# A change to a kernel

A Trainium2 kernel in raw Bass. Each change is traced through the code before it is run; then its result is given, and at the end why.

## The inputs

From the reference program:

~~~python
kernel_name = 'mk_xattn_seq_d4_seqx_r4_0c6d8c'
~~~

The reference program's inputs, by name, type and shape:

~~~text
x: float32 [2, 1024, 256]
ctx_1024: float32 [2, 77, 256]
mask_1xS2_bf0: bool [1, 77]
L0_xattn_norm1_scale: float32 [256]
L0_xattn_norm2_scale: float32 [256]
L0_xattn_Wq: float32 [256, 256]
L0_xattn_bq: float32 [256]
L0_xattn_Wk: float32 [256, 256]
L0_xattn_bk: float32 [256]
L0_xattn_Wv: float32 [256, 256]
L0_xattn_bv: float32 [256]
L0_xattn_Wz: float32 [256, 256]
L0_xattn_bz: float32 [256]
L0_xattn_Wgz: float32 [256, 256]
L0_xattn_bgz: float32 [256]
L0_xattn_Wgh: float32 [256, 256]
L0_xattn_bgh: float32 [256]
L0_xattn_Wg1: float32 [256, 64]
L0_xattn_bg1: float32 [64]
L0_xattn_Wg2: float32 [64, 256]
L0_xattn_bg2: float32 [256]
L0_xattn_Wgc1: float32 [256, 64]
L0_xattn_bgc1: float32 [64]
L0_xattn_Wgc2: float32 [64, 256]
L0_xattn_bgc2: float32 [256]
L0_xattn_Awq: float32 [256, 256]
L0_xattn_abq: float32 [256]
L0_xattn_Awk: float32 [256, 256]
L0_xattn_abk: float32 [256]
L0_xattn_Awv: float32 [256, 256]
L0_xattn_abv: float32 [256]
L0_xattn_Awo: float32 [256, 256]
L0_xattn_abo: float32 [256]
L0_xattn_Wf1: float32 [256, 1024]
L0_xattn_bf1: float32 [1024]
L0_xattn_Wf2: float32 [1024, 256]
L0_xattn_bf2: float32 [256]
L1_xattn_norm1_w: float32 [256]
L1_xattn_norm1_b: float32 [256]
L1_xattn_norm2_w: float32 [256]
L1_xattn_norm2_b: float32 [256]
L1_xattn_norm3_w: float32 [256]
L1_xattn_norm3_b: float32 [256]
L1_xattn_gamma1: float32 [256]
L1_xattn_gamma2: float32 [256]
L1_xattn_fc1_w: float32 [4, 256]
L1_xattn_fc1_b: float32 [4]
L1_xattn_fc2_w: float32 [256, 4]
L1_xattn_fc2_b: float32 [256]
L2_xattn_Wq: float32 [256, 256]
L2_xattn_bq: float32 [256]
L2_xattn_Wk: float32 [256, 256]
L2_xattn_bk: float32 [256]
L2_xattn_Wv: float32 [256, 256]
L2_xattn_bv: float32 [256]
L2_xattn_Wo: float32 [256, 256]
L2_xattn_ln_gamma: float32 [256]
L2_xattn_ln_beta: float32 [256]
L3_xattn_m_norm_w: float32 [256]
L3_xattn_in_proj_w: float32 [256, 1288]
L3_xattn_conv_w: float32 [768, 4]
L3_xattn_conv_b: float32 [768]
L3_xattn_dt_bias: float32 [8]
L3_xattn_A_log: float32 [8]
L3_xattn_D_skip: float32 [8]
L3_xattn_gnorm_w: float32 [512]
L3_xattn_out_proj_w: float32 [512, 256]
L3_xattn_ca_ln_w: float32 [256]
L3_xattn_ca_ln_b: float32 [256]
L3_xattn_Wq: float32 [256, 256]
L3_xattn_Wk: float32 [256, 256]
L3_xattn_Wv: float32 [256, 256]
L3_xattn_Wo: float32 [256, 256]
~~~

## The kernel

This version passes the check below. Parts that the changes do not touch are left out, as marked.

~~~python
from contextlib import ExitStack
import numpy as np
import concourse.bass as bass
from concourse import mybir
F32 = mybir.dt.float32
BF16 = mybir.dt.bfloat16
I32 = mybir.dt.int32
U8 = mybir.dt.uint8
ALU = mybir.AluOpType
ACT = mybir.ActivationFunctionType
AX = mybir.AxisListType
P = 128
B, S, D, M = 2, 1024, 256, 77
DC = D // P
T = 512
J = S // T
SUB = T // P
SLOTS = 8
ROWC = -(-SLOTS * M // P)
HALF = 4 * M
DI, DS, HM, PD = 512, 128, 8, 64
XBC = (DI + 2 * DS) // P
TAPS = 4
SWEEPS_BF, SWEEPS_F = 2, 3
FALLBACK_TEST = ALU.is_lt
TOL = 2.0 ** -20
# ... lines 27 to 51 left out
CONST = {"ident": (0, 128), "mean": (128, 256), "last": (256, 384),
         "future": (396, 524), "ones": (524, 652), "eps6": (652, 653), "eps5": (653, 654), "neg": (660, 661), "sel": (661, 665), "half": (665, 667), "head": (667, 675), "row": (675, 678), "same": (678, 806), "copy": (806, 934)}
NCONST = 934
def constants():
    c = np.zeros((P, NCONST), np.float32)
    p = np.arange(P)
    def put(name, v):
        c[:, CONST[name][0]:CONST[name][1]] = v
    put("ident", np.eye(P))
    put("mean", 1.0 / D)
    put("last", (p == P - 1)[:, None] * np.ones(P))
    put("future", np.where(p[:, None] > p[None, :], -1e30, 0.0))
    put("ones", 1.0)
    put("eps6", 1e-6)
    put("eps5", 1e-5)
# ... lines 67 to 79 left out
def xattn_stack_kernel(nc, xT, ctxT, mask, maskc, vecs, m0, m1, m2, rows6, consts, outT):
    vcol, nvec, mats, sizes = layout()
    with ExitStack() as ctx:
        def sb(name, shape, dt=F32):
            return ctx.enter_context(nc.sbuf_tensor(name, shape, dt))
        sems = {}
        SHARED = (
# ... lines 87 to 127 left out
        before, home = {}, {}
# ... lines 129 to 133 left out
        STARTED = {"vector": ("opg", "x1", "x3", "y", "xh")}
# ... lines 135 to 137 left out
        def begin(eng, engine):
            for name in STARTED[engine]:
                eng.sem_inc(sem(name), 1)
        def sem(name):
            name = home.get(name, name)
            if name not in sems:
                sems[name] = ctx.enter_context(nc.semaphore(name))
            return sems[name]
        def after(name, n):
            return sem(name), n + before.get(name, 0)
        X = sb("X", [P, DC, B, S])
        CX = sb("CX", [P, DC, B * M])
        CN = sb("CN", [P, NCONST])
        VC = sb("VC", [P, nvec])
        WA = sb("WA", [P, sizes[0]])
        WB = sb("WB", [P, sizes[2]])
        KB = sb("KB", [P, B * S])
        VB = sb("VB", [P, B * 12 * P])
        KF = sb("KF", [P, 2, 2, B, M])
        VS = sb("VS", [M, 2, B, D])
        CB = sb("CB", [P, 32])
        MX = sb("MX", [P, B, 2, SLOTS])
        IR = sb("IR", [P, B * J, SUB])
        RS = sb("RS", [P, B, 2, SLOTS])
        ARENA = 26640
        AR = sb("AR", [P, ARENA])
        ps = ctx.enter_context(nc.psum_tensor("ps", [P, 8, 512], F32))
        def cn(name, rows=P):
            return CN[0:rows, CONST[name][0]:CONST[name][1]]
        def v(name, k=0):
            return VC[:, vcol[name][0] + k:vcol[name][0] + k + 1]
        def w(name, chunks):
            which, lo, hi = mats[name]
            return (WA, WA, WB)[which][:, lo:hi].rearrange("p (c n) -> p c n", c=chunks)
        class Carver:
            def __init__(self, at=0):
                self.at = at
            def take(self, *shape, parts=P):
                n = int(np.prod(shape))
                a = AR[0:parts, self.at:self.at + n]
                self.at += n
                assert self.at <= ARENA, self.at
                if len(shape) == 1:
                    return a
                names = "abcdef"[:len(shape)]
                pat = "p (" + " ".join(names) + ") -> p " + " ".join(names)
                return a.rearrange(pat, **{k: s for k, s in zip(names[:-1], shape[:-1])})
        c1 = Carver()
        XN = c1.take(DC, B, S)
        H = c1.take(DC, B, J, T + 1)
        lower = c1.at
        Z = c1.take(DC, B, S)
        ZG = c1.take(DC, B, S)
        OPG = c1.take(DC, B, S)
        sweeps_at = c1.at
        UG = [[c1.take(T) for _ in range(DC)] for _ in range(B)]
        GZ = [[c1.take(T) for _ in range(DC)] for _ in range(B)]
        AA = [[c1.take(T) for _ in range(DC)] for _ in range(B)]
        HB = VB[:, 0:DC * B * J * (T + 2) // 2].bitcast(BF16).rearrange(
            "p (c b j s) -> p c b j s", c=DC, b=B, j=J)
        WGB = KB[:, 0:DC * D // 2].bitcast(BF16).rearrange(
            "p (c n) -> p c n", c=DC)
        OKC = sb("OKC", [P, 8])
        TOT = sb("TOT", [1, 4])
        FLAG = sb("FLAG", [1, 4], I32)
        UX = sb("UX", [P, 4, DC, B])
        c1b = Carver(sweeps_at)
        SQ = [c1b.take(DC, T) for _ in range(B)]
        RT = [c1b.take(T) for _ in range(B)]
        GG = [c1b.take(T) for _ in range(B)]
        UNITS = range(B * J)
# ... lines 209 to 211 left out
        GB = [c1c.take(DC, T) for _ in range(B)]
        assert c1c.at <= lower
        c3 = Carver(lower)
        QS = [c3.take(DC, T) for _ in range(B)]
        PX = [c3.take(8 * T + 256) for _ in range(B)]
        PT = [a[:, 0:6 * T].rearrange("p (k t) -> p k t", k=6) for a in PX]
        ST = [c3.take(DC, T) for _ in range(B)]
        PF = [[a[:, 6 * T + k * ROWC * P:6 * T + (k + 1) * ROWC * P] for k in range(2)] for a in PX]
        PTX = [a[0:M, 0:8 * T].rearrange("m (s r t) -> m s r t", s=2, r=4) for a in PX]
        MXP = [VB[:, b * 1024:b * 1024 + T].rearrange("p (s n) -> p s n", s=SUB) for b in range(B)]
        MXT = [VB[:, b * 1024 + T:b * 1024 + 2 * T] for b in range(B)]
        PR = [[PF[b][k][:, 0:SLOTS * M].rearrange("p (h m) -> p h m", h=SLOTS) for k in range(2)] for b in range(B)]
        XC = [c3.take(DC, T) for _ in range(B)]
        RTB = [c3.take(T) for _ in range(B)]
        FH = [[QS[b][:, k, :] if k < 2 else PT[b][:, k - 2, :] for k in range(8)] for b in range(B)]
        KEPT = sb("KEPT", [P, DC * B * M + 2 * D + 2 * P + B * 32])
        NXS = KEPT[:, 0:DC * B * M].rearrange("p (c n) -> p c n", c=DC)
        ECA, ECB = (KEPT[:, DC * B * M + k * D:DC * B * M + (k + 1) * D] for k in range(2))
        G6, GS = (KEPT[:, DC * B * M + 2 * D + k * P:DC * B * M + 2 * D + (k + 1) * P] for k in range(2))
        NF = KEPT[0:M, DC * B * M + 2 * D + 2 * P:].rearrange("m (b n) -> m b n", b=B)
        c4 = Carver(DC * B * S)
        R6 = c4.take(5, D)
        CXC = c4.take(DC, B * M)
        CSQ = c4.take(DC, B * M)
        CRT = c4.take(B * M)
# ... lines 237 to 244 left out
        WU = c4r.take(T)
        VR = c4r.take(T)
        U6 = c4r.take(T)
        UTK = c4r.take(SUB, P)
        USR = c4r.take(B, S)
        YSR = c4r.take(B, S)
        MN = c4r.take(B, SUB * J)
        assert c4r.at <= lower
        PE1 = [PX[n][:, 0:8 * T] for n in range(2)]
        XE = [PX[1][:, mo * 4 * T:(mo + 1) * 4 * T] for mo in range(DC)]
        O6 = [QS[n // 2][:, n % 2, :] for n in range(2 * B)]
        RD = [XC[n // 2][:, n % 2, :] for n in range(2 * B)]
        FREE = (0, 1, 2, 4, 5, 6, 0, 1)
        GROUPS = ((0, 3), (3, 6), (6, 8))
# ... lines 259 to 261 left out
        PT1 = [a[0:M, 0, :] for a in XC1]
        c7 = Carver(0)
        XBW = XBC * (T + TAPS - 1)
        xb = [c7.take(XBW) for _ in range(B)]
        XB = [a.rearrange("p (c n) -> p c n", c=XBC) for a in xb]
        CV = [c7.take(XBC, T) for _ in range(B)]
        ZF = [c7.take(4, T) for _ in range(B)]
        ef = [c7.take(4 * T) for _ in range(B)]
        EF = [a.rearrange("p (c t) -> p c t", c=4) for a in ef]
        XN3 = [c7.take(DC, T) for _ in range(B)] + [KB[:, k * DC * T:(k + 1) * DC * T].rearrange("p (c t) -> p c t", c=DC) for k in range(B)]
        STATE = [c7.take(DI) for _ in range(B)]
        RN = [c7.take(T) for _ in range(B)]
        BT = [c7.take(P) for _ in range(B)]
        HIST = [c7.take(XBC, TAPS - 1) for _ in range(B)]
        IDB = c7.take(P // 2).bitcast(BF16)
        FUTB = c7.take(P // 2).bitcast(BF16)
        N8 = c7.take(HM * P // 2).bitcast(BF16).rearrange("p (h n) -> p h n", h=HM)
        SQ7 = [CV[q % B][:, 2 * (q // B):2 * (q // B) + 2, :] for q in UNITS]
        RT7 = [CV[q % B][:, 4 + q // B, :] for q in UNITS]
        DM = [xb[b][:, 0:1024].rearrange("p (h n) -> p h n", h=HM) for b in range(B)]
        DTX, WX, SE, YT = ([xb[b][:, k:k + 512] for b in range(B)] for k in (1024, 1536, 2048, 2560))
        LAM, ETR, DTR, LR = (ef[0][:, k * T:(k + 1) * T] for k in range(4))
        WR, RR = (ef[1][:, k * T:(k + 1) * T] for k in range(2))
        PARTL = [ef[1][:, 2 * T + k * T // 2:2 * T + (k + 1) * T // 2].bitcast(BF16) for k in range(3)]
        DTM, WM, EEN = (VB[:, k * T:(k + 1) * T].rearrange("p (s n) -> p s n", s=SUB) for k in range(3))
        LP = [VB[:, 3 * T + q * T // 2:3 * T + (q + 1) * T // 2].bitcast(BF16) for q in UNITS]
        D8 = VB[:, 5 * T:6 * T].bitcast(BF16).rearrange("p (h n) -> p h n", h=HM)
        TOT6 = sb("TOT6", [P, 2])
        MKU = sb("MKU", [P, -(-M // 4)], I32)
        MKC = sb("MKC", [P, 1], I32)
        ONE2 = sb("ONE2", [M, 2, 32])
        ONEP = {p: (CN[0:M, CONST["ones"][0]:CONST["ones"][0] + 32],) for p in ("a0", "a3")}
        ONEP["a2"] = (ONE2[:, 0, :], ONE2[:, 1, :])
        KEEP = sb("KEEP", [P, M])
        NEG3 = sb("NEG3", [P, HALF], BF16)
        ONESB = sb("ONESB", [P, P], BF16)
        class Chain:
            PER = 160
            def __init__(self, eng, name):
                self.eng, self.sem, self.base, self.n, self.j = eng, sem(name), 0, 0, 0
            def link(self, ins):
                self.n += 1
                ins.then_inc(self.sem, 1)
                self.eng.wait_ge(self.sem, self.j * self.PER + (self.base + self.n))
            def enter(self, j):
                self.base += self.n
                self.n, self.j = 0, j
            def turn(self):
                assert self.n < self.PER, self.n
                self.eng.sem_inc(self.sem, self.PER - self.n)
            def leave(self, trips):
                self.base += self.PER * trips
                self.n, self.j = 0, 0
        def mm(out, lhsT, rhs, first=True, last=True):
            return nc.tensor.matmul(out, lhsT, rhs, start=first, stop=last)
        def nk(j, per, k):
            return j * per + (k + 1)
        def n2(j, b):
            return nk(j, B, b)
        def tj(j):
            return bass.ds(j * T, T)
        def feat(w_, c, mo):
            return w_[:, c, mo * P:(mo + 1) * P]
        def bc(a, n, axis):
            a = a.unsqueeze(axis)
            shape = list(a.shape)
            shape[axis] = n
            return a.broadcast_to(shape)
        def bank(b, k):
            return ps[:, 4 * b + k, :]
        def bank1(q, k):
            return ps[:, 2 * q + k, :]
        def part_of(q):
            return q % B, slice(q // B * T, (q // B + 1) * T)
        def rows(q):
            return slice(32 * q, 32 * q + 32)
        BS = range(B)
        vidx = {"CQb": 0, "gcb": 2, "zgb": 3, "xob": 5, "q3b": 7, "A": 9, "negm": 10, "xb2": 11}
        def cb(name, k=0):
            return CB[:, vidx[name] + k:vidx[name] + k + 1]
        CQ = w("WqT", 2)
        CG = w("WkT", 2)
        NORMS = {"r1": 0, "r2": B * J, "l1": 2 * B * J, "x3": 3 * B * J, "r3": 4 * B * J, "l3": 5 * B * J}
        CENTRED = {"l1": 0, "x3": B * J, "l3": 2 * B * J}
        RT_OF = {"r1": RTR1, "r2": RTB, "l1": RT1, "x3": RTB, "r3": RT7, "l3": RTB}
        LAYER = {"a0": 0, "a2": 1, "a3": 2}
        SETS = {"a0": 0, "a2": 2 * B * J, "a3": 6 * B * J}
        CHUNKS = {"a0": 0, "a2": 4 * J, "a3": 8 * J}
        KEYS = {"a0": 0, "a2": 2, "a3": 6}
        PARTS = {"a0": 1, "a2": 2, "a3": 1}
        def norm_pe(pe, p, j, sq, mean, units=BS, at=bank, meanwhile=None):
            if mean:
                for b in units:
                    pe.wait_ge(*after("norm_sum", CENTRED[p] + n2(j, b)))
                    mm(at(b, 0), cn("mean"), sq[b][:, 0, :]).then_inc(sem("norm_mean"), 1)
            if meanwhile:
                meanwhile(0)
                meanwhile(1)
            for b in units:
                pe.wait_ge(*after("norm_sqs", NORMS[p] + n2(j, b)))
                mm(at(b, 1), cn("mean"), sq[b][:, 0, :]).then_inc(sem("norm_ms"), 1)
        def norm_act(act, p, j, src, sq, eps, mean, xc=None, units=BS, at=bank):
            for b in units:
                if mean:
                    act.wait_ge(*after("norm_xc", CENTRED[p] + n2(j, b)))
                nc.scalar.activation(sq[b][:, :, :], xc[b] if mean else src(b), ACT.Square).then_inc(sem("norm_sq"), 1)
            nc.scalar.preload_act_table_set("natural_log_exp_and_others")
            for b in units:
                rt = RT_OF[p][b]
                act.wait_ge(*after("norm_ms", NORMS[p] + n2(j, b)))
                nc.scalar.activation(rt, at(b, 1), ACT.Ln, bias=cn(eps)).then_inc(sem("norm_ln"), 1)
                act.wait_ge(*after("norm_ln", NORMS[p] + n2(j, b)))
                nc.scalar.activation(rt, rt, ACT.Exp, scale=-0.5).then_inc(sem("norm_rt"), 1)
        def norm_dve(dve, p, j, src, rt, out, mean, xc=None, sq=None, units=BS, at=bank):
            if mean:
                for b in units:
                    nc.vector.tensor_tensor(sq[b][:, 0, :], src(b)[:, 0], src(b)[:, 1], ALU.add).then_inc(sem("norm_sum"), 1)
                for b in units:
                    dve.wait_ge(*after("norm_mean", CENTRED[p] + n2(j, b)))
                    nc.vector.tensor_tensor(xc[b], src(b), bc(at(b, 0), DC, 1), ALU.subtract).then_inc(sem("norm_xc"), 1)
            for b in units:
                dve.wait_ge(*after("norm_sq", NORMS[p] + n2(j, b)))
                nc.vector.tensor_tensor(sq[b][:, 0], sq[b][:, 0], sq[b][:, 1], ALU.add).then_inc(sem("norm_sqs"), 1)
            for b in units:
                dve.wait_ge(*after("norm_rt", NORMS[p] + n2(j, b)))
                nc.vector.tensor_tensor(out(b), xc[b] if mean else src(b), bc(rt[b], DC, 1), ALU.mult).then_inc(sem("norm_xn"), 1)
        K_BANK, V_BANK = {"a0": 2, "a2": 6, "a3": 0}, {"a0": 6, "a2": 5, "a3": 2}
        def keys_pe(pe, p, wk):
            for g in range(2):
                for c in range(DC):
                    last = mm(ps[:, K_BANK[p] + g, 0:B * M], feat(wk, c, g), CX[:, c, :], c == 0, c == DC - 1)
                last.then_inc(sem("kv_kp"), 1)
        def values_pe(pe, p, wv):
            for b in BS:
                for c in range(DC):
                    last = mm(ps[0:M, V_BANK[p], b * D:(b + 1) * D], CX[:, c, b * M:(b + 1) * M], wv[:, c, :], c == 0, c == DC - 1)
            last.then_inc(sem("kv_vp"), 1)
        def prep_act(act, p):
            act.wait_ge(*after("kv_vp", LAYER[p] + 1))
            if PARTS[p] == 1:
                nc.scalar.activation(VS[:, 0, :, :].rearrange("m b n -> m (b n)"), ps[0:M, V_BANK[p], :], ACT.Copy).then_inc(sem("kv_vs"), 1)
                return
            act.wait_ge(*after("vz", 1))
            for k in range(2):
                half = slice(16 * k, 16 * k + 16)
                ins = nc.scalar.activation(VS[:, k, :, :].rearrange("m b (h n) -> m (b h) n", n=32)[:, :, half],
                                           ps[0:M, V_BANK[p], :].rearrange("m (h n) -> m h n", n=32)[:, :, half], ACT.Copy)
            ins.then_inc(sem("kv_vs"), 1)
        def prep_dve(dve, p, bias):
            for g in range(2):
                keys = ps[:, K_BANK[p] + g, 0:B * M]
                dve.wait_ge(*after("kv_kp", 2 * LAYER[p] + g + 1))
                if p == "a3":
                    nc.vector.scalar_tensor_tensor(out=KF[:, 0, g, :, :], in0=keys.rearrange("p (b m) -> p b m", b=B), scalar=32 ** -0.5,
                                                   in1=bc(KEEP[:, :], B, 1), op0=ALU.mult, op1=ALU.mult).then_inc(sem("kv_kb"), 1)
                for k in range(PARTS[p]) if p != "a3" else ():
                    nc.vector.tensor_scalar(KF[:, k, g, :, :].rearrange("p b m -> p (b m)"), keys, v(bias, g),
                                            32 ** -0.5 if PARTS[p] == 1 else cn("half")[:, k:k + 1], ALU.add, ALU.mult).then_inc(sem("kv_kb"), 1)
        def key_sets(p):
            return [(g, k) for g in range(DC) for k in range(PARTS[p])]
        def nset(p, j, i, b):
            return SETS[p] + nk(j, DC * PARTS[p] * B, i * B + b)
        def nchunk(p, j, g, b):
            return CHUNKS[p] + nk(j, DC * B, g * B + b)
        def nunit(p, j, b):
            return LAYER[p] * B * J + n2(j, b)
        def attn_pe(pe, p, j, masked=False):
            sets = key_sets(p)
            for i, (g, k) in enumerate(sets):
                for b in BS:
                    if i == 0:
                        pe.wait_ge(*after("att_q", CHUNKS[p] + nk(j, 4, 2 * b + 1)))
                    else:
                        pe.wait_ge(*after("att_mx", nset(p, j, i - 1, b)))
                    for r in range(4) if masked else ():
                        mm(bank(b, r)[:, 0:HALF], ONESB[32 * r:32 * r + 32, :], NEG3[32 * r:32 * r + 32, :], True, False)
                    for s in range(SUB):
                        for r in range(4):
                            row = slice(32 * r, 32 * r + 32)
                            last = mm(bank(b, r)[:, s * M:(s + 1) * M], QS[b][row, g, s * P:(s + 1) * P], KF[row, k, g, b, :], not masked, s == SUB - 1 or not masked)
                    last.then_inc(sem("att_p1"), 1)
            for b in BS:
                pe.wait_ge(*after("att_mx", nset(p, j, len(sets) - 1, b)))
                for s in range(SUB):
                    last = nc.tensor.transpose(bank(b, 0)[:, s * P:(s + 1) * P], MXP[b][:, s, :], cn("ident"))
                last.then_inc(sem("att_mt"), 1)
            for g in range(DC):
                for k in range(PARTS[p]):
                    i = sets.index((g, k))
# ... lines 451 to 464 left out
                for b in BS:
                    pe.wait_ge(*after("att_ex", nset(p, j, sets.index((g, PARTS[p] - 1)), b)))
                    for to in range(2):
                        for k in range(PARTS[p]):
                            for r in range(4):
                                head = slice(g * P + 32 * r, g * P + 32 * r + 32)
                                lhsT = ONEP[p][k] if to else VS[:, k, b, head]
                                last = mm(bank(b, to)[32 * r:32 * r + 32, :], lhsT, PTX[b][:, k, r, :], k == 0, k == PARTS[p] - 1)
                    last.then_inc(sem("att_pv"), 1)
        def attn_act(act, p, j, bias=0.0):
# ... lines 475 to 499 left out
        def lin_pe(pe, sig, j, wname_or_ap, rhs, order, ready=None, batches=BS):
            for b in batches:
                if ready is not None:
                    ready(b)
                for mo in range(DC):
                    for c in range(DC):
                        last = mm(bank(b, order[mo]), feat(wname_or_ap, c, mo), rhs(b, c), c == 0, c == DC - 1)
                    last.then_inc(sem(sig), 1)
# ... lines 508 to 524 left out
        def of(name, b):
            return name + "01"[b]
        block = ctx.enter_context(nc.Block())
        def xs(b, j):
            return X[:, :, b, tj(j)]
# ... lines 530 to 554 left out
        def _(pool):
# ... lines 556 to 577 left out
            nc.gpsimd.memset(VB[:, 0:B * 1024], 0.0).then_inc(sem("mz"), 1)
            pool.wait_ge(*after("x3", 4 * J))
            for b in BS:
                nc.gpsimd.memset(STATE[b], 0.0).then_inc(sem("m0"), 1)
# ... lines 582 to 591 left out
        def _(pe):
# ... lines 593 to 599 left out
            for c in range(DC):
                last = nc.tensor.transpose(ps[:, 6, c * P:(c + 1) * P], F6C[:, c * P:(c + 1) * P], cn("ident"))
            last.then_inc(sem("s_mm"), 1)
            pe.wait_ge(*after("e6", 1))
            for c in range(DC):
                last = nc.tensor.transpose(ps[:, 7, c * P:(c + 1) * P], E6[:, c * P:(c + 1) * P], cn("ident"))
            last.then_inc(sem("s_mm"), 1)
            pe.wait_ge(*after("cn_sq", 1))
# ... lines 608 to 610 left out
            pe.wait_ge(*after("ft6", 2))
            for t, to in ((FT6, 6), (ET6, 7)):
                for c in range(DC):
                    last = mm(ps[:, to, 0:P], t[:, c, :], t[:, c, :], c == 0, c == DC - 1)
                last.then_inc(sem("g6_mm"), 1)
            pe.wait_ge(*after("nxs", 2))
# ... lines 617 to 619 left out
            last.then_inc(sem("nf_mm"), 1)
            norm_pe(pe, "r1", 0, SQR1, False, UNITS, lambda q, k: ps[:, q, :])
            pe.wait_ge(*after("ld_w0", 16))
            pe.wait_ge(*after("g6", 2))
# ... lines 624 to 646 left out
            with pe.Fori(0, J) as j:
                pe.wait_ge(*after("opg", j * B))
                pe.wait_ge(*after("norm_xn", NORMS["r1"] + B * J))
                lin_pe(pe, "z_mm", j, w("Wz", 2), lambda b, c: XN[:, c, b, tj(j)], (2, 3))
                for b in BS:
                    for c in range(DC):
                        last = mm(bank(b, 1), CG[:, c, 0:P], XN[:, c, b, tj(j)], c == 0, c == DC - 1)
                    last.then_inc(sem("g_mm"), 1)
                for b in BS:
                    pe.wait_ge(*after("z", nk(j, 4, 2 * b + 1)))
                    for mo in range(DC):
                        for c in range(DC):
                            last = mm(bank(b, 2 * mo), feat(w("Wgz", 2), c, mo), Z[:, c, b, tj(j)], c == 0, c == DC - 1)
                        last.then_inc(sem("zg_mm"), 1)
                for b in BS:
                    pe.wait_ge(*after("gg", n2(j, b)))
                    for k, (lo, mo, to) in enumerate(((0, 0, 3), (0, 1, 1), (64, 0, 0), (64, 1, 2))):
                        if k == 2:
                            pe.wait_ge(*after("zg", nk(j, 4, 2 * b + 1)))
                        mm(bank(b, to), WA[lo:lo + 64, mats["Wg2c"][1] + mo * P:mats["Wg2c"][1] + (mo + 1) * P], GG[b][lo:lo + 64, :]).then_inc(sem("gam_mm"), 1)
            pe.wait_ge(*after("opg", B * J))
            def sweep(j, hin, wgt):
                for q in range(2 * B):
                    jj, b = q // B, q % B
                    pe.wait_ge(*after("h", nk(j, 8, 2 * q + 1)))
                    for mo in range(DC):
                        for c in range(DC):
                            last = mm(bank(b, 2 * jj + mo), wgt[:, c, mo * P:(mo + 1) * P], hin[:, c, b, jj, 0:T], c == 0, False)
                        last = mm(bank(b, 2 * jj + mo), cn("ident"), ZG[:, mo, b, jj * T:(jj + 1) * T], False, True)
                        last.then_inc(sem("hm"), 1)
            with pe.Fori(0, SWEEPS_BF) as j:
                sweep(j, HB, WGB)
            sweep(SWEEPS_BF, HB, WGB)
            with pe.Fori(0, SWEEPS_F) as j:
                sweep(j + (SWEEPS_BF + 1), H, w("Wgh", 2))
            sweep(SWEEPS_BF + SWEEPS_F + 1, H, w("Wgh", 2))
            pe.wait_ge(*after("g", 8 * (SWEEPS_BF + SWEEPS_F + 2)))
            pe.wait_ge(*after("ld_kv0", 16))
            pe.wait_ge(*after("ld_cx", 16))
            keys_pe(pe, "a0", w("Awk", 2))
            values_pe(pe, "a0", w("Awv", 2))
            def queries(j):
                lin_pe(pe, "q0_mm", j, CQ, lambda b, c: XN[:, c, b, tj(j)], (0, 1))
            queries(0)
            pe.wait_ge(*after("okc", 8))
            mm(ps[0:1, 7, 0:8], cn("ones")[:, 0:1], OKC[:, :]).then_inc(sem("count"), 1)
            pe.wait_ge(*after("flag", 1))
            need = pe.value_load(FLAG[0:1, 0:1], min_val=0, max_val=1)
            with pe.If(need == 1):
                for jj in range(J):
                    with pe.Fori(0, T) as t:
                        pe.wait_ge(*after("xh", t + jj * (T + 1)))
                        for mo in range(DC):
                            for c in range(DC):
                                last = mm(ps[:, 7, mo * B:(mo + 1) * B], feat(w("Wgh", 2), c, mo), H[:, c, :, jj, bass.ds(t, 1)].rearrange("p b s -> p (b s)"), c == 0, c == DC - 1)
                        last.then_inc(sem("xm"), 1)
            pe.wait_ge(*after("decided", 1))
            pe.wait_ge(*after("ld_ffn", 16))
            pe.wait_ge(*after("kv_kb", KEYS["a0"] + 2))
            pe.wait_ge(*after("kv_vs", LAYER["a0"] + 1))
            def half_of_layer0(j):
                pe.wait_ge(*after("x1", j * B))
                attn_pe(pe, "a0", j)
                for b in BS:
                    pe.wait_ge(*after("att_ctx", nchunk("a0", j, 1, b)))
                    for mo in range(DC):
                        for c in range(DC):
                            mm(bank(b, mo), feat(w("Awo", 2), c, mo), ST[b][:, c, :], c == 0, False)
                        for c in range(DC):
                            last = mm(bank(b, mo), feat(w("Wv", 2), c, mo), XN[:, c, b, tj(j)], False, c == DC - 1)
                        last.then_inc(sem("xr_mm"), 1)
                for b in BS:
                    pe.wait_ge(*after("xr", n2(j, b)))
                norm_pe(pe, "r2", j, ST, False)
                for k in range(9):
                    for b in BS:
                        if k < 8:
                            if k == 0:
                                pe.wait_ge(*after("norm_xn", NORMS["r2"] + n2(j, b)))
                            if k >= 2:
                                pe.wait_ge(*after("ff", nk(j, 16, 2 * (k - 2) + b)))
                            for c in range(DC):
                                last = mm(bank(b, k % 2), feat(w("Wf1", 2), c, k), XC[b][:, c, :], c == 0, c == DC - 1)
                            last.then_inc(sem("f1_mm"), 1)
                        if k >= 1:
                            pe.wait_ge(*after("ff", nk(j, 16, 2 * (k - 1) + b)))
                            for mo in range(DC):
                                last = mm(bank(b, 2 + mo), feat(w("Wf2", 8), k - 1, mo), FH[b][k - 1], k == 1, k == 8)
                            if k == 8:
                                last.then_inc(sem("f2_mm"), 1)
            with pe.Fori(0, J - 1) as j:
                half_of_layer0(j)
                queries(j + 1)
            half_of_layer0(J - 1)
            pe.wait_ge(*after("x1", B * J))
            norm_pe(pe, "l1", 0, SQ1, True, UNITS, bank1)
            for q in UNITS:
                b, span = part_of(q)
                pe.wait_ge(*after("f", DC * (q + 1)))
                for s in range(SUB):
                    for c in range(DC):
                        t = span.start + s * P
                        last = mm(bank1(q, 0)[:, s * M:(s + 1) * M], X[:, c, b, t:t + P], NXS[:, c, b * M:(b + 1) * M], c == 0, c == DC - 1)
                last.then_inc(sem("b1_sc"), 1)
            for q in UNITS:
                pe.wait_ge(*after("b1_pn", q + 1))
                for s in range(SUB):
                    last = nc.tensor.transpose(bank1(q, 1)[0:M, s * P:(s + 1) * P], PR[q % B][q // B][:, s, 0:M], cn("ident"))
                last.then_inc(sem("b1_tr"), 1)
            for q in UNITS:
                pe.wait_ge(*after("b1_pt", q + 1))
                last = mm(ps[rows(q), 0, :], NF[0:M, q % B, :], PT1[q])
            last.then_inc(sem("h4_mm"), 1)
            pe.wait_ge(*after("ld_w12", 16))
            keys_pe(pe, "a2", w("Wk2", 2))
            pe.wait_ge(*after("u5", 1))
            mm(ps[:, 2, :], G6, U5).then_inc(sem("wu_mm"), 1)
            values_pe(pe, "a2", w("Wv2", 2))
            pe.wait_ge(*after("wu", 1))
            mm(ps[:, 4, :], cn("same"), WU).then_inc(sem("var_mm"), 1)
            pe.wait_ge(*after("ld_w3", 16))
            for mo in range(DC):
                for c in range(DC):
                    mm(ps[:, 3, mo:mo + 1], feat(w("Wq3", 2), c, mo), v("cab", c), c == 0, c == DC - 1)
                for c in range(DC):
                    last = mm(ps[:, 3, 2 + mo:3 + mo], feat(w("Wo2", 2), c, mo), v("bv2", c), c == 0, c == DC - 1)
            last.then_inc(sem("q3b_mm"), 1)
            pe.wait_ge(*after("u6", 1))
            for s in range(SUB):
                last = nc.tensor.transpose(ps[:, 1, s * P:(s + 1) * P], U6[:, s * P:(s + 1) * P], cn("ident"))
            last.then_inc(sem("ut_mm"), 1)
            pe.wait_ge(*after("ut", 1))
            pe.wait_ge(*after("q3w", 1))
            for q in UNITS:
                mm(ps[:, q, :], cn("copy")[rows(q)], U6[rows(q)]).then_inc(sem("rep_mm"), 1)
            pe.wait_ge(*after("kv_kb", KEYS["a2"] + 4))
            pe.wait_ge(*after("kv_vs", LAYER["a2"] + 1))
            pe.wait_ge(*after("v_ln", 1))
            for q in UNITS:
                mm(ps[:, 4 + q, :], GS[rows(q)], U6[rows(q)]).then_inc(sem("rep_mm"), 1)
            pe.wait_ge(*after("us", B * J))
            pe.wait_ge(*after("ys", B * J))
            def half_set(n):
                return 4 * (n % 2)
            def linear(mo, to):
                for q in UNITS:
                    last = mm(ps[:, to + q, :], ECA[rows(q), mo * P:(mo + 1) * P], U5[rows(q)])
                last.then_inc(sem("e_mm"), 1)
            def maxima(b, i, to):
                for g in range(4):
                    t, half = 2 * i + g // 2, g % 2
                    last = mm(ps[:, to + g, :], USR[rows(g), b, t * P:(t + 1) * P], YSR[rows(g), b, half * T:(half + 1) * T])
                last.then_inc(sem("p1"), 1)
            def turned(b, to):
                pe.wait_ge(*after("mx4", b + 1))
                for t in range(SUB * J):
                    last = nc.tensor.transpose(ps[:, to + t // 4, (t % 4) * P:(t % 4 + 1) * P], MX4[:, t, :], cn("ident"))
                last.then_inc(sem("mr_mm"), 1)
            linear(0, 0)
            maxima(0, 0, 4)
            pe.wait_ge(*after("xev", 1))
            maxima(0, 1, 0)
            pe.wait_ge(*after("mn", 1))
            maxima(0, 2, 4)
            pe.wait_ge(*after("mn", 2))
            maxima(0, 3, 0)
            pe.wait_ge(*after("mn", 3))
            maxima(1, 0, 4)
            turned(0, 0)
            pe.wait_ge(*after("mn", 5))
            linear(1, 4)
            pe.wait_ge(*after("um", 1))
            maxima(1, 1, 0)
            pe.wait_ge(*after("xev", 2))
            maxima(1, 2, 4)
            pe.wait_ge(*after("mn", 6))
            maxima(1, 3, 0)
            turned(1, 4)
            def weights(n, m):
                b, half = n // 2, n % 2
                first, past = GROUPS[m]
                order = 3 * n + m
                if order == 0:
                    pe.wait_ge(*after("mn", 8))
                elif order == 1:
                    pe.wait_ge(*after("um", 2))
                else:
# ... lines 834 to 838 left out
            def values(n, i):
                b = n // 2
                pe.wait_ge(*after("p2e", 3 * n + 2 + i))
                if n >= 2 and i == 0:
                    pe.wait_ge(*after("d_ln", n - 1))
                for g in range(4):
                    k = 4 * i + g
                    last = mm(ps[rows(g), half_set(n) + 3, :], UTK[:, g, 32 * (B * i + b):32 * (B * i + b) + 32], PE1[n % 2][:, k * T:(k + 1) * T], i == 0, i == 1)
                last.then_inc(sem("o6_mm"), 1)
            def den(n):
                pe.wait_ge(*after("o6c", n + 1))
                mm(ps[:, half_set(n) + 3, :], cn("row")[:, 1:2].broadcast_to([P, P]), O6[n]).then_inc(sem("den_mm"), 1)
# ... lines 851 to 860 left out
            def output(n):
                pe.wait_ge(*after("oo", n + 1))
                for mo in range(DC):
                    if n == 3:
                        pe.wait_ge(*after("x2", mo + 1))
                    mm(ps[:, FREE[2 * n + mo], :], ECB[:, mo * P:(mo + 1) * P], O6[n]).then_inc(sem("x2_mm"), 1)
# ... lines 867 to 871 left out
            def queries2(j, batches):
                lin_pe(pe, "q2_mm", j, w("Wq2", 2), lambda b, c: X[:, c, b, tj(j)], (2, 3), None, batches)
            def half_of_layer2(j, meanwhile=None):
                pe.wait_ge(*after("x3", j * 4))
                attn_pe(pe, "a2", j)
                for b in BS:
                    pe.wait_ge(*after("att_ctx", nchunk("a2", j, 1, b)))
                    for mo in range(DC):
                        for c in range(DC):
                            last = mm(bank(b, mo), feat(w("Wo2", 2), c, mo), ST[b][:, c, :], c == 0, c == DC - 1)
                        last.then_inc(sem("o2_mm"), 1)
                for b in BS:
                    pe.wait_ge(*after("o2", nk(j, 4, 2 * b + 1)))
                norm_pe(pe, "x3", j, ST, True, meanwhile=meanwhile)
            queries2(0, BS)
            pe.wait_ge(*after("kv_kb", KEYS["a2"] + 4))
# ... lines 888 to 891 left out
            half_of_layer2(J - 1)
            pe.wait_ge(*after("x3", 4 * J))
            pe.wait_ge(*after("w3ready", 1))
            win = w("Win", 2)
# ... lines 896 to 899 left out
            pe.wait_ge(*after("kv_vs", LAYER["a3"] + 1))
            norm_pe(pe, "r3", 0, SQ7, False, UNITS, lambda q, k: ps[:, 4 + q, :])
            for q in UNITS:
                pe.wait_ge(*after("norm_xn", NORMS["r3"] + q + 1))
                for c in range(DC):
                    last = mm(ps[32 * q:32 * q + 32, 3, :], w("Wdt", 2)[:, c, :], XN3[q][:, c, :], c == 0, c == DC - 1)
            last.then_inc(sem("dt_mm"), 1)
            for piece, b, j, s in mamba_order():
# ... lines 908 to 923 left out
                elif piece == "rows":
                    pe.wait_ge(sem("rows"), 1)
                    for k in range(SUB):
                        last = nc.tensor.transpose(ps[:, 4, k * P:(k + 1) * P], DTR[:, k * P:(k + 1) * P], cn("ident"))
                    for k in range(SUB):
                        last = nc.tensor.transpose(ps[:, 6, k * P:(k + 1) * P], LR[:, k * P:(k + 1) * P], cn("ident"))
                    last.then_inc(sem("rows_mm"), 1)
                    pe.wait_ge(sem("ew"), 1)
                    for k in range(SUB):
                        last = nc.tensor.transpose(ps[:, 5, k * P:(k + 1) * P], WR[:, k * P:(k + 1) * P], cn("ident"))
                    last.then_inc(sem("rows_mm"), 1)
                    pe.wait_ge(sem("ltm"), 1)
# ... lines 936 to 950 left out
                elif piece == "s1":
# ... lines 952 to 956 left out
                    for c in range(4):
                        last = nc.tensor.transpose(bank(b, 0)[:, c * P:(c + 1) * P], CV[b][:, c, sub], cn("ident"))
                    last.then_inc(sem(of("xt_mm", b)), 1)
                    nc.tensor.transpose(bank(b, 1)[:, 0:P], CV[b][:, 4, sub], cn("ident"))
                    mm(bank(b, 1)[:, P:2 * P], CV[b][:, 4, sub], CV[b][:, 5, sub]).then_inc(sem(of("g7_mm", b)), 1)
                    for half in range(2):
# ... lines 963 to 985 left out
                elif piece == "out":
# ... lines 987 to 992 left out
                    for c in range(2):
                        last = mm(bank(b, 0), cn("ones"), EF[b][:, c, :], c == 0, c == 1)
                    last.then_inc(sem(of("ms", b)), 1)
            for b in BS:
                pe.wait_ge(*after(of("x4", b), J))
            with pe.Fori(0, J) as j:
                pe.wait_ge(*after("y", j * B))
                norm_pe(pe, "l3", j, ST, True)
                lin_pe(pe, "q3_mm", j, w("Wq3", 2), lambda b, c: XC[b][:, c, :], (2, 3), lambda b: pe.wait_ge(*after("norm_xn", NORMS["l3"] + n2(j, b))))
                for b in BS:
                    pe.wait_ge(*after("att_q", CHUNKS["a3"] + nk(j, 4, 2 * b + 1)))
# ... lines 1004 to 1011 left out
        def _(act):
# ... lines 1013 to 1029 left out
            act.wait_ge(*after("ld_x", 16))
            norm_act(act, "r1", 0, lambda q: X[:, :, part_of(q)[0], part_of(q)[1]], SQR1, "eps6", False, None, UNITS, lambda q, k: ps[:, q, :])
            with act.Fori(0, J) as j:
                act.wait_ge(*after("opg", j * B))
# ... lines 1034 to 1041 left out
                for b in BS:
                    for k, (dst, bias, to) in enumerate(((GB[b][:, 0], v("bg2", 0), 3), (GB[b][:, 1], v("bg2", 1), 1),
                                                         (SQ[b][:, 0], v("bgc2", 0), 0), (SQ[b][:, 1], v("bgc2", 1), 2))):
                        act.wait_ge(*after("gam_mm", nk(j, 8, 4 * b + k)))
                        nc.scalar.activation(dst, bank(b, to), ACT.Sigmoid, bias=bias).then_inc(sem("gam"), 1)
            def gates(j):
                for q in range(2 * B):
                    jj, b = q // B, q % B
                    for mo in range(DC):
                        act.wait_ge(*after("hm", nk(j, 8, 2 * q + mo)))
                        act.wait_ge(*after("h", nk(j, 8, 4 + 2 * q + mo)))
                        nc.scalar.activation(UG[b][mo], bank(b, 2 * jj + mo), ACT.Sigmoid).then_inc(sem("g"), 1)
# ... lines 1054 to 1080 left out
            with act.Fori(0, J) as j:
# ... lines 1082 to 1087 left out
                for b in BS:
                    act.wait_ge(*after("xr", n2(j, b)))
                norm_act(act, "r2", j, lambda b: xs(b, j), ST, "eps6", False)
                for k in range(8):
                    for b in BS:
                        act.wait_ge(*after("f1_mm", nk(j, 16, 2 * k + b)))
                        nc.scalar.activation(FH[b][k], bank(b, k % 2), ACT.Gelu_apprx_tanh, bias=v("bf1", k)).then_inc(sem("ff"), 1)
            norm_act(act, "l1", 0, None, SQ1, "eps5", True, XC1, UNITS, bank1)
            for q in UNITS:
                b, span = part_of(q)
                act.wait_ge(*after("norm_xn", NORMS["l1"] + q + 1))
                for c in range(DC):
                    nc.scalar.activation(X[:, c, b, span], XC1[q][:, c, :], ACT.Identity, bias=v("l1b2", c), scale=v("l1w2", c)).then_inc(sem("f"), 1)
# ... lines 1101 to 1125 left out
            def weights(n, m):
                first, past = GROUPS[m]
                to = 4 * ((3 * n + m) % 2)
                act.wait_ge(*after("p2", 3 * n + m + 1))
                nc.scalar.activation(PE1[n % 2][:, first * T:past * T], ps[:, to:to + past - first, :].rearrange("p k n -> p (k n)"), ACT.Exp).then_inc(sem("p2e"), 1)
            def den(n):
                act.wait_ge(*after("den_mm", n + 1))
                nc.scalar.activation(RD[n], ps[:, 4 * (n % 2) + 3, :], ACT.Ln).then_inc(sem("d_ln"), 1)
                act.wait_ge(*after("d_ln", n + 1))
                nc.scalar.activation(RD[n], RD[n], ACT.Exp, scale=-1.0).then_inc(sem("d_r"), 1)
# ... lines 1136 to 1146 left out
            with act.Fori(0, J) as j:
# ... lines 1148 to 1151 left out
                attn_act(act, "a2", j)
                norm_act(act, "x3", j, None, ST, "eps5", True, XC)
            prep_act(act, "a3")
            act.wait_ge(*after("x3", 4 * J))
            norm_act(act, "r3", 0, lambda q: X[:, :, part_of(q)[0], part_of(q)[1]], SQ7, "eps5", False, None, UNITS, lambda q, k: ps[:, 4 + q, :])
            act.wait_ge(sem("dt1"), 1)
            nc.scalar.activation(ETR, ETR, ACT.Exp, scale=-1.0).then_inc(sem("et"), 1)
            act.wait_ge(sem("et"), 1)
            nc.scalar.activation(ETR, ETR, ACT.Ln, bias=cn("ones")[:, 0:1]).then_inc(sem("l1p"), 1)
            act.wait_ge(sem("led"), 1)
            nc.scalar.activation(WR, WR, ACT.Exp).then_inc(sem("ew"), 1)
            for piece, b, j, s in mamba_order():
                n = 4 * j + s
                if piece == "in":
# ... lines 1166 to 1168 left out
                    elif k == 0:
                        act.wait_ge(*after("norm_xn", NORMS["r3"] + B * J))
                    act.wait_ge(*after(of("in_mm", b), 10 * j + k + 1))
                    nc.scalar.activation(XB[b][:, k, TAPS - 1:], bank(b, k % 4), ACT.Copy)
# ... lines 1173 to 1205 left out
            with act.Fori(0, J) as j:
                for b in BS:
                    act.wait_ge(*after(of("x4", b), J))
                act.wait_ge(*after("y", j * B))
                norm_act(act, "l3", j, None, ST, "eps5", True, XC)
                for b in BS:
                    for mo in range(DC):
# ... lines 1213 to 1216 left out
        def _(dve):
            begin(dve, "vector")
            ch = Chain(dve, "dve_step")
            TT, TS, STT = nc.vector.tensor_tensor, nc.vector.tensor_scalar, nc.vector.scalar_tensor_tensor
# ... lines 1221 to 1246 left out
            dve.wait_ge(*after("ld_x", 16))
            norm_dve(dve, "r1", 0, lambda q: X[:, :, part_of(q)[0], part_of(q)[1]], RTR1, lambda q: XN[:, :, part_of(q)[0], part_of(q)[1]], False, None, SQR1,
                     UNITS, lambda q, k: ps[:, q, :])
            dve.wait_ge(*after("ld_w0", 16))
# ... lines 1251 to 1351 left out
            with dve.Fori(0, J) as j:
# ... lines 1353 to 1361 left out
                for b in BS:
                    dve.wait_ge(*after("xr", n2(j, b)))
                norm_dve(dve, "r2", j, lambda b: xs(b, j), RTB, lambda b: XC[b], False, None, ST)
                for b in BS:
                    dve.wait_ge(*after("f2_mm", n2(j, b)))
# ... lines 1367 to 1372 left out
            dve.wait_ge(*after("x1", B * J))
            norm_dve(dve, "l1", 0, lambda q: X[:, :, part_of(q)[0], part_of(q)[1]], RT1, lambda q: XC1[q], True, XC1, SQ1, UNITS, bank1)
            for q in UNITS:
                dve.wait_ge(*after("b1_sc", q + 1))
# ... lines 1377 to 1394 left out
            TS(NEG3[:, :].rearrange("p (h m) -> p h m", h=4), bc(KEEP[:, :], 4, 1), cn("neg"), None, ALU.mult)
            ch.link(nc.vector.tensor_copy(ONESB[:, :], cn("ones")))
            TS(KEEP[:, :], KEEP[:, :], -1.0, 1.0, ALU.mult, ALU.add)
            for c in range(DC):
# ... lines 1399 to 1409 left out
            ET_A = cb("A")
# ... lines 1411 to 1421 left out
            def maxima(b, i, at):
                dve.wait_ge(*after("p1", 4 * b + i + 1))
                nc.vector.tensor_reduce(MN[:, b, 2 * i:2 * i + 2], ps[:, at:at + 4, :].rearrange("p (t k) n -> p t (k n)", t=2), AX.X, ALU.max,
                                        negate=True).then_inc(sem("mn"), 1)
            def turned(b):
                dve.wait_ge(*after("mn", 4 * b + 4))
                if b == 0:
                    dve.wait_ge(*after("mz", 2))
                else:
                    dve.wait_ge(*after("mr_mm", 1))
                nc.vector.tensor_copy(MX4.rearrange("p t (g n) -> p t g n", g=4)[:, :, :, 6], bc(MN[:, b, :], 4, 2)).then_inc(sem("mx4"), 1)
            def lowered(b, at):
                dve.wait_ge(*after("mr_mm", b + 1))
                TT(USR[:, b, :], USR[:, b, :], ps[:, at:at + 2, :].rearrange("p k n -> p (k n)"), ALU.add).then_inc(sem("um"), 1)
# ... lines 1436 to 1444 left out
            def kept(n):
                dve.wait_ge(*after("o6_mm", 2 * n + 2))
                nc.vector.tensor_copy(O6[n], ps[:, 4 * (n % 2) + 3, :]).then_inc(sem("o6c"), 1)
            def scaled(n):
                dve.wait_ge(*after("d_r", n + 1))
                dve.wait_ge(*after("o6c", n + 1))
                TT(O6[n], O6[n], RD[n], ALU.mult).then_inc(sem("oo"), 1)
            def added(n):
                b, half = n // 2, n % 2
                for mo in range(DC):
                    xd = X[:, mo, b, half * T:(half + 1) * T]
                    dve.wait_ge(*after("x2_mm", 2 * n + mo + 1))
                    TT(xd, ps[:, FREE[2 * n + mo], :], xd, ALU.add).then_inc(sem("x2"), 1)
# ... lines 1458 to 1468 left out
            with dve.Fori(0, J) as j:
# ... lines 1470 to 1476 left out
                dve.wait_ge(*after("o2", nk(j, 4, 3)))
                norm_dve(dve, "x3", j, lambda b: xs(b, j), RTB, lambda b: XC[b], True, XC, ST)
                for b in BS:
                    dve.wait_ge(*after("norm_xn", NORMS["x3"] + n2(j, b)))
                    for c in range(DC):
                        TS(X[:, c, b, tj(j)], XC[b][:, c, :], v("lg2", c), v("lb2", c), ALU.mult, ALU.add).then_inc(sem("x3"), 1)
                ch.turn()
            ch.leave(J)
            dve.wait_ge(*after("x3", 4 * J))
            prep_dve(dve, "a3", None)
            TS(IDB, cn("ident"), 1.0, None, ALU.mult)
            TS(FUTB, cn("future"), 1.0, None, ALU.mult)
            TS(N8[0:96], bc(cn("head", 96), P, 2), -1.0, None, ALU.mult)
            nc.vector.tensor_copy(D8[0:96], bc(cn("head", 96), P, 2)).then_inc(sem("d8"), 1)
            norm_dve(dve, "r3", 0, lambda q: X[:, :, part_of(q)[0], part_of(q)[1]], RT7, lambda q: XN3[q], False, None, SQ7, UNITS, lambda q, k: ps[:, 4 + q, :])
            dve.wait_ge(sem("dt_mm"), 1)
            ch.link(TS(LAM, ps[:, 3, :], v("dtb"), None, ALU.add))
# ... lines 1494 to 1497 left out
            for s in range(SUB):
                sub = slice(s * P, (s + 1) * P)
                ins = nc.vector.tensor_tensor_scan(LR[:, sub], cn("ones"), LAM[:, sub], 0.0, ALU.mult, ALU.add)
            ins.then_inc(sem("rows"), 1)
            dve.wait_ge(sem("rows"), 1)
# ... lines 1503 to 1571 left out
            with dve.Fori(0, J) as j:
                ch.enter(j)
                norm_dve(dve, "l3", j, lambda b: xs(b, j), RTB, lambda b: XC[b], True, XC, ST)
                attn_dve(dve, "a3", j)
                for b in BS:
# ... lines 1577 to 1583 left out
def pack_cols(a, n):
    out = np.zeros((n * P,), np.float32)
    a = np.asarray(a).reshape(-1)
    out[:a.size] = a
    return out.reshape(n, P).T
def kernel(**inputs):
# ... lines 1590 to 1595 left out
    def chunks(a):
        k, n = a.shape
        return a.reshape(k // P, P, n).transpose(1, 0, 2).reshape(P, -1)
    vecs = np.zeros((P, nvec), f)
    def put(name, a, n):
        vecs[:, vcol[name][0]:vcol[name][1]] = pack_cols(a, n)
# ... lines 1602 to 1622 left out
    def putm(name, a):
        which, lo, hi = mats[name]
        packs[which][:, lo:hi] = a
# ... lines 1626 to 1655 left out
    args = [nc.dram_tensor(f"in_{k}", a.shape, mybir.dt.from_np(a.dtype), kind="ExternalInput").ap() for k, a in arrays.items()]
    out = nc.dram_tensor("out", (P, DC, B, S), F32, kind="ExternalOutput").ap()
# ... lines 1658 to 1662 left out
~~~

## The check

Each version is built for the chip and then run in the instruction-level simulator with its race detector on. The run must end, and the outputs must be finite and agree with the reference within bounds. A version can fail by a data race, a semaphore race, a deadlock, NaN or inf, wrong values, a read of memory that it has not written, or a refusal by the build. The simulator fills memory that was never written with NaN and refuses most reads of bytes that still belong to an earlier tile. The race detector takes semaphore waits and drains, with what follows from them, as order. Queue order serves between TensorE's matmuls and transposes, except in the row-tile case below; on another engine it does not order a compute instruction's write after an earlier compute instruction's read, whatever the distance. It also counts as data races, when nothing orders them, two engines on one PSUM bank and 32-partition quadrant, reads included; two matmuls from different row tiles of one tiling mode into one bank and quadrant; and two Pool instructions in which different Q7 cores both read or both write the same 16 partitions, the cores being counted from each operand's start partition. A wait on an engine's compute instruction covers its earlier compute instructions. Most reads of SBUF or PSUM bytes last written under another tensor's name are refused, padding included.

## Change 1, to the kernel above

~~~diff
--- before.py
+++ after.py
@@ -349,7 +349,12 @@
         CHUNKS = {"a0": 0, "a2": 4 * J, "a3": 8 * J}
         KEYS = {"a0": 0, "a2": 2, "a3": 6}
         PARTS = {"a0": 1, "a2": 2, "a3": 1}
+        SPINS = {"r1": (0, 0), "r2": (16, 8), "l1": (8, 10), "x3": (10, 8), "r3": (0, 8), "l3": (24, 10)}
+        def spin(n):
+            for _ in range(n):
+                mm(ps[:, 7, 0:P], cn("ident"), cn("ones"))
         def norm_pe(pe, p, j, sq, mean, units=BS, at=bank, meanwhile=None):
+            spin(SPINS[p][0])
             if mean:
                 for b in units:
                     pe.wait_ge(*after("norm_sum", CENTRED[p] + n2(j, b)))
@@ -357,6 +362,7 @@
             if meanwhile:
                 meanwhile(0)
                 meanwhile(1)
+            spin(SPINS[p][1])
             for b in units:
                 pe.wait_ge(*after("norm_sqs", NORMS[p] + n2(j, b)))
                 mm(at(b, 1), cn("mean"), sq[b][:, 0, :]).then_inc(sem("norm_ms"), 1)
@@ -740,6 +746,7 @@
             half_of_layer0(J - 1)
             pe.wait_ge(*after("x1", B * J))
             norm_pe(pe, "l1", 0, SQ1, True, UNITS, bank1)
+            spin(24)
             for q in UNITS:
                 b, span = part_of(q)
                 pe.wait_ge(*after("f", DC * (q + 1)))
~~~

### Trace

1. Hunks in diff order.
 - Hunk 1 adds the table `SPINS` and `spin(n)`, which issues n matmuls `mm(ps[:, 7, 0:P], cn("ident"), cn("ones"))`. They touch bank 7, columns 0 to 127, all four quadrants, and carry no semaphore. It also puts `spin(SPINS[p][0])` at the head of `norm_pe`.
 - Hunk 2 puts `spin(SPINS[p][1])` between the mean/meanwhile part and the `norm_ms` matmuls.
 - Hunk 3 puts `spin(24)` after `norm_pe(pe, "l1", ...)` and before the `b1_sc` loop.

2. Operands. `CONST["ident"]` is (0, 128) and `"ones"` is (524, 652), so both are [128, 128] F32 in SBUF. The output is 128 fp32 columns, within one bank. `start` and `stop` are both true. CN is already used by earlier PE work before r2, such as transposes with `cn("ident")`. Legal, and the bytes are written.

3. r1 has (0, 0), so nothing is issued there.

4. r2 has (16, 8). Here `at` is `bank`, so `norm_ms` goes to banks 1 and 5, and bank 7 is `bank(1, 3)`. Question: does another engine still read bank 7 at the first spin? Attention scores used `bank(b, r)` with r up to 3. PE has waited on `att_mx` and, for each g and b, on `att_ex`, then on `att_ctx` and on `xr` for both b. At j=0 the `xm` use of bank 7 precedes `decided`, and the `count` use precedes `flag`. The earlier f2 result in bank 7 is covered by `x1` at j*B for j=1. Later, f2 starts afresh in bank 7 at `k == 1`, on the same engine. The bodies of attn_act and attn_dve are left out, but the printed waits cover the score readers. No fault shows here.

5. l1, opening spins (8, 10). PE has waited on `x1` at B*J = 4, after the last f2 use. `at` is `bank1`, ps[:, 2*q + k]. The means for q=0..3 go to banks 0, 2, 4, 6, and DVE reads those for `norm_xc`. Bank 7 is idle, so the eight and the ten spins collide with nothing there.

6. l1, the `norm_ms` matmuls. `mm(at(b, 1), cn("mean"), sq[b][:, 0, :]).then_inc(sem("norm_ms"), 1)` runs for q=0, 1, 2, 3, writing banks 1, 3, 5, 7. For q=3 the output is all 512 columns of bank 7. ScalarE then runs `act.wait_ge(*after("norm_ms", NORMS[p] + n2(j, b)))` and `nc.scalar.activation(rt, at(b, 1), ACT.Ln, ...)`, reading ps[:, 7, :] for q=3.

7. Question: does anything hold `spin(24)` until that Ln has read? After the q=3 matmul, PE's next instructions are the 24 spins into ps[:, 7, 0:128]. The first wait following is `pe.wait_ge(*after("f", DC * (q + 1)))`, which comes after the spins. No wait on `norm_ln`, `norm_rt` or `norm_xn` stands between. Before the change that `f` wait was the next PE instruction, and `b1_sc` writes only even banks; the bank 7 transposes came after `b1_pn`. So the spins and the Ln have no order between them, since the semaphore covers only the q=3 matmul and what precedes it.

8. Consequence. The spin writes all four quadrants of bank 7 while ScalarE may read it, and replaces 128 columns of mean squares by 1.0. The Trainium skill's PSUM page states that a TensorE write and a ScalarE read on one bank and quadrant must be kept apart by a semaphore, the hardware not arbitrating. Both accesses are always executed.

9. x3 has (10, 8). The second spin follows `meanwhile(0)` and `meanwhile(1)`. `queries2` writes banks `(2, 3)`, which for b=1 includes bank 7. The call passing `meanwhile` is left out, so this remains a likely second overwrite of unread queries, not decided here.

10. r3 has (0, 8) before the ms matmuls, which only then write banks 4 to 7; the preceding lines 896 to 899 are left out. l3 has (24, 10), before `q3_mm` writes bank 7; what lines 1004 to 1011 do is not shown. Neither is needed for the verdict.

11. Weighing. The build should accept the operands, and no semaphore count changes, so neither a hang nor a semaphore race is suggested. The first certain fault is at l1: `spin(24)` against the Ln of q=3 in bank 7, unordered on every schedule. Wrong values would come only behind it. The forecast is a data race.

Verdict before the run: it fails with a data race (chance of passing: 3 in 100).

### Result

The version failed with a data race.

~~~text
PsumBankConflict: PSUM bank conflict (core 0): Activation READ(ps) and the earlier PE WRITE(ps) both use PSUM bank 7, partitions 0-31, and nothing orders them: the earlier instruction is PE instruction #818 and engine Activation is only synchronized with PE instructions through #803.
Prior Instruction I-1229 :  PE Matmult out=[dt.float32@ps_set+3584:[[4096, 128], [1, 128]]] in=[dt.float32@CN_set+524:[[934, 128], [1, 128]], dt.float32@CN_set:[[934, 128], [1, 128]]] start_tensor_calc=True stop_tensor_calc=True tile_size=(128, 128) tile_position=(0, 0) 
Current Instruction I-3769 : ACT Activation wait:S[norm_ms]>=12 out=[dt.float32@AR_set+15624:[[26640, 128], [1, 512]]] in=[dt.float32@ps_set+3584:[[4096, 128], [1, 512]], dt.float32@CN_set+653:[[934, 128], [1, 1]], 1, 0] func=ActivationFunctionType.Ln  update:S[norm_ln]++1
~~~

## Trying a fix

Step 7 found this: Activation I-3769 is the q=3 Ln at norm_ms>=12 (NORMS["l1"] 8 plus 4), and PE #818 is a spin into bank 7, offset 3584, past the #803 that Activation is synchronized with. Step 9's slip needs mending too: the x3 spins likely overwrite queries in bank 7. Each spin needs a bank without a pending reader.

~~~diff
--- before.py
+++ after.py
@@ -351,9 +351,9 @@
         PARTS = {"a0": 1, "a2": 2, "a3": 1}
         SPINS = {"r1": (0, 0), "r2": (16, 8), "l1": (8, 10), "x3": (10, 8), "r3": (0, 8), "l3": (24, 10)}
-        def spin(n):
+        def spin(n, to):
             for _ in range(n):
-                mm(ps[:, 7, 0:P], cn("ident"), cn("ones"))
+                mm(to[:, 0:P], cn("ident"), cn("ones"))
         def norm_pe(pe, p, j, sq, mean, units=BS, at=bank, meanwhile=None):
-            spin(SPINS[p][0])
+            spin(SPINS[p][0], at(units[0], 0))
             if mean:
                 for b in units:
@@ -363,5 +363,5 @@
                 meanwhile(0)
                 meanwhile(1)
-            spin(SPINS[p][1])
+            spin(SPINS[p][1], at(units[0], 1))
             for b in units:
                 pe.wait_ge(*after("norm_sqs", NORMS[p] + n2(j, b)))
@@ -747,5 +747,5 @@
             pe.wait_ge(*after("x1", B * J))
             norm_pe(pe, "l1", 0, SQ1, True, UNITS, bank1)
-            spin(24)
+            spin(24, bank1(0, 0))
             for q in UNITS:
                 b, span = part_of(q)
~~~

After l1, the norm_sqs waits follow every norm_xc read, so bank 0 is free for the 24 spins. Opening spins use bank 0 after xr, x1, o2 or x4/y. The second spins use the first unit's mean-square bank before its real matmul, so x3 queries in banks 2, 3, 6 and 7 survive. No count changes. The remaining risk is a left-out reader of bank 1 before l3, likely already covered by x4. Chance of passing: 88 in 100.

The patched version passed the check.

The pass confirms that the race is gone. It cures the fault: all spins stay and no wait is added, and each group writes a bank whose last reader PE has already waited for, as far as the printed lines show. Banks 2, 4 and 6 would serve the 24 spins as well. The x3 part rests on the left-out `meanwhile` call, r3 (bank 4) on the left-out lines 896 to 899, and l3 on left-out readers; no move was tested alone, and the patched version was not run on a chip.

## Why change 1 failed

The rule is in the message and in the Trainium skill's PSUM page: a TensorE write and a ScalarE read on one bank and quadrant need a semaphore between them, and a matmul's signal covers only that matmul and what precedes it.

Before the change, PE's next instruction after the l1 mean squares was the wait on `f`, and the first matmuls behind it wrote only even banks.

On a chip the fault is real too: overlap raises `PSUM_COLLISION`, and a spin that lands first replaces mean squares by 1.0 (not run).

The trace in hindsight. Step 7 decided it, and it holds. The recounts of steps 5 and 6 hold too: means in banks 0, 2, 4, 6, mean squares in 1, 3, 5, 7, `x1` at 4.

Step 9's suspicion, x3's eight spins after `queries2` fills bank 7 for b=1, was never run by itself: the patched version keeps those spins but sends them to bank 1, so no run shows whether bank 7 was a fault there. In the same way its pass says nothing of bank 7 in steps 4, 5 and 10, because the spins of r2, l1, r3 and l3 moved as well; it shows only that their new banks are free at those points. Steps 4, 9 and 10 leaned on left-out lines, and say so.

To carry over. When filler matmuls with no semaphore are added after a signalled matmul, check for the filler's bank and quadrants whether PE's waits, with what follows from them, already cover the last access by another engine; the signal just sent covers only that matmul and what stands before it.
